# A change to a kernel

A Trainium2 kernel in raw Bass. Each change is traced through the code before it is run; then its result is given, and at the end why.

## The inputs

The reference program's inputs, by name, type and shape:

~~~text
x: float32 [2708, 512]
adj: int32 [2708, 2708]
L0_gnn_w_self: float32 [512, 512]
L0_gnn_w_neigh: float32 [512, 512]
L1_gnn_W_self: float32 [512, 512]
L1_gnn_b_self: float32 [512]
L1_gnn_W_nb: float32 [512, 512]
L1_gnn_b_nb: float32 [512]
L1_gnn_W_comb: float32 [1024, 512]
L1_gnn_b_comb: float32 [512]
L2_gnn_W_nb: float32 [512, 512]
L2_gnn_b_nb: float32 [512]
L2_gnn_W_line: float32 [512, 512]
L2_gnn_b_line: float32 [512]
L3_gnn_W: float32 [8, 512, 64]
L3_gnn_a1: float32 [8, 64]
L3_gnn_a2: float32 [8, 64]
~~~

## The kernel

This version passes the check below. Parts that the changes do not touch are left out, as marked.

~~~python
import concourse.bass as bass
from concourse import mybir
from contextlib import ExitStack
DT = mybir.dt
ALU = mybir.AluOpType
ACT = mybir.ActivationFunctionType
AX = mybir.AxisListType
RMAX = bass.bass_isa.ReduceOp.max
P = 128
N = 2708
D = 512
NT = (N + P - 1) // P
NP = NT * P
TAIL = N - (NT - 1) * P
KT = D // P
H, O = 8, 64
OC = O + 1
MC = 96
PB = D // MC
NB = (NT + PB - 1) // PB
KEEP = 64
EPS = 1e-5
H_SCALE = 2.0 ** 11
W_SCALE = 2.0 ** 8
Y_SCALE = 2.0 ** 8
UNSCALE = 1.0 / (H_SCALE * W_SCALE)
EDGE = 2.0
def pipeline(eng, stages, period=2, begin=None, until=None):
    high, low = max(l for l, _ in stages), min(l for l, _ in stages)
    first, last = period - low, NT - 2 - high
    turns = max(0, (last - first + 1) // period)
    def step(u, base):
        for lead, fn in stages:
            if isinstance(u, int):
                if 0 <= u + lead < NT:
                    fn(u + lead, (u + lead) % period)
            else:
                fn(u + lead, (base + lead) % period)
    for u in range(-high if begin is None else begin, first if until is None else until):
        step(u, u)
    if until is not None:
        return
    if turns > 0:
        with eng.Fori(first, first + (turns - 1) * period + 1, period) as u:
            for k in range(period):
                step(u + k, first + k)
    for u in range(first + turns * period, NT - low):
        step(u, u)
def inner(t, least):
    return not isinstance(t, int) or t >= least
def gnn_program(nc, x_in, adj, w_self0, w_neigh0, w_self1, b_self1, w_nb1, b_nb1, w_comb, b_comb,
                w_nb2, b_nb2, w_line2, b_line2, w3, a1, a2, out):
    ctx = ExitStack()
    with ctx:
        f32, f16, bf16, u8, i32 = DT.float32, DT.float16, DT.bfloat16, DT.uint8, DT.int32
        def sb(name, shape, dt):
            return ctx.enter_context(nc.sbuf_tensor(name, shape, dt))
        sems = {}
        def S(name):
            if name not in sems:
                sems[name] = ctx.enter_context(nc.semaphore(name))
            return sems[name]
        w_parts = nc.dram_tensor("w_parts", [5, P, 2 * KT * D], f16).ap()
        self_rows = nc.dram_tensor("self_rows", [NT, P, D], f32).ap()
        h0_row = nc.dram_tensor("h0_row", [NT, P], f32).ap()
        ratio_rows = nc.dram_tensor("ratio_rows", [H * NT, P], f32).ap()
        ratio_flat = ratio_rows.rearrange("a b -> (a b)")
        V = sb("neigh_code", [P, NT, NP], u8)
        X = sb("residual", [P, NT, D], f32)
        Yr = sb("products", [P, NT * H * OC + MC - OC], f32)
        Z = sb("arena", [P, 14080], f32)
        SMALL = sb("small", [P, 416], f32)
        def carve(region, byte, shape, dt):
            size = {f32: 4, i32: 4, f16: 2, bf16: 2, u8: 1}[dt]
            count = 1
            for n in shape:
                count *= n
            v = region[:, byte // 4: byte // 4 + (count * size + 3) // 4].bitcast(dt)
            if len(shape) == 1:
                return v
            names = "abcd"[:len(shape)]
            return v.rearrange(f"p ({' '.join(names)}) -> p {' '.join(names)}", **dict(zip(names[1:], shape[1:])))
# ... lines 83 to 85 left out
        Y = Yr[:, 0:NT * D].bitcast(f16).rearrange("p (t s n) -> p t s n", s=2, n=D)
# ... lines 87 to 97 left out
        biasC = carve(Z, 48384, [D], f32)
        biasA = carve(Z, 51200, [D], f32)
# ... lines 100 to 109 left out
        junk_v = carve(Z, 45056, [2816], bf16)
        adj_in = carve(Xf, 0, [4, N], i32)
        prob = [carve(Z, 11264 * k, [NP], f32) for k in range(3)]
        ratio = [carve(Z, 33792 + 11264 * k, [NP], f32) for k in range(2)]
        rT = carve(Z, 16384, [2, P], f32)
        ones_f = carve(Z, 17408, [P], f32)
        mean_lo = carve(Z, 18432, [D], f32)
        mean_hi = carve(Z, 20480, [D], f32)
        f1 = carve(Z, 28672, [H, NT], f32)
        f2 = carve(Z, 29376, [H, NT], f32)
        fmax = carve(Z, 30080, [2, H], f32)
        gmax = carve(Z, 30144, [2, H], f32)
        zmax = carve(Z, 30208, [H], f32)
        guard = carve(Z, 30240, [H], f32)
# ... lines 124 to 128 left out
        raw = carve(Xf, 0, [5, KT, D], f32)
        a12 = carve(Xf, 40960, [2, D], f32)
        wc = carve(Vf, 0, [2, KT, D], f32)
        wT = carve(Vf, 16384, [2, KT, D], f32)
        wP = carve(Vf, 32768, [KT, D], f32)
        parts = [carve(Vf, 40960 + 8192 * k, [2, KT, D], f16) for k in range(2)]
        bcols = carve(Vf, 57344, [KT, P], f32)
# ... lines 136 to 146 left out
        iso = carve(SMALL, 528, [NT], f32)
# ... lines 148 to 154 left out
        before = carve(SMALL, 1048, [NT + P], bf16)
        tri = carve(SMALL, 1348, [P], bf16)
        PS = ctx.enter_context(nc.psum_tensor("PS", [P, 8, D], f32))
# ... lines 158 to 161 left out
        d_neg = carve(small2, 704, [H, NT], f32)
        carry = carve(small2, 0, [2, P], bf16)
        block = ctx.enter_context(nc.Block())
        def everyone(eng, k):
            eng.drain().then_inc(S("phase"), 1)
            eng.wait_ge(S("phase"), 4 * k)
        SPLITS = [(0, 0, False), (1, 1, True), (2, 2, True), (3, 3, False), (4, 4, False)]
        MATS = {1: [1, 2], 2: [3, 4], 3: [5]}
        def parts_of(m):
            return Wt[:, 0] if m == 0 else parts[m % 2]
        def rows(k):
            return P if k < NT - 1 else TAIL
        def parity_count(t, s):
            return 8 * (t - s) + 16
        def adj_count(t, s4):
            return 4 * (t - s4) + 16
        def unit(h2, hh, jt):
            return (2 * h2 + hh) * NT + jt
        def head_col(region, h2, hh, jt):
            return region[:, :, :].rearrange("p h t -> p (h t)")[:, bass.ds(unit(h2, hh, jt), 1)]
        def wh_tile(h2, hh, jt):
            return Yr[:, bass.ds(unit(h2, hh, jt) * OC, MC)]
        def heads(eng, work, before=None, extra={}):
            def head(h2, hh):
                n = 2 * h2 + hh
                if before:
# ... lines 188 to 205 left out
        def project_dve(dve, l, part="all"):
            b0 = NT * l
            if l >= 2:
                dve.wait_ge(S("g_x"), NT * (l - 2) + 4 if part == "first tiles" else NT * (l - 1))
            def rows_of(t, s):
                return x_stage[:, s, :] if l == 0 else X[:, t, :]
            def statistics(t, s4):
                s = s4 % 2
                if l == 0:
                    dve.wait_ge(S(f"x{s4}"), adj_count(t, s4))
                if l == 1:
                    dve.wait_ge(S(f"xr{s}"), parity_count(t, s))
                    dve.scalar_tensor_tensor(tmpa[:, :], biasA[:, :], s_col[:, bass.ds(t, 1)], own0[:, t, :],
                                             ALU.mult, ALU.add).then_inc(S("p_t0"), 1)
                    dve.wait_ge(S("p_t0"), t + 1)
                    dve.scalar_tensor_tensor(X[:, t, :], tmpa[:, :], 0.0, X[:, t, :], ALU.max, ALU.add)\
                        .then_inc(S("p_x1"), 1)
                    dve.wait_ge(S("p_x1"), t + 1)
                dve.memset(spare[:, 0:1], 0.0)
                dve.bn_stats(st6[:, s, :], rows_of(t, s4)).then_inc(S("p_st"), 1)
# ... lines 226 to 241 left out
            def low_part(t, s4):
                s = s4 % 2
                dve.wait_ge(S("p_hi"), b0 + t + 1)
                if inner(t, 2):
                    dve.wait_ge(S("p_tr"), b0 + t - 1)
                dve.scalar_tensor_tensor(h_lo[:, s, :], xn[:, s, :], 0.0, h_hi[:, s, :], ALU.max, ALU.subtract)\
                    .then_inc(S("p_lo"), 1)
            def results(t, s):
                if l < 3:
                    dve.wait_ge(S("p_mm"), b0 + t + 1)
                if l == 1:
                    if inner(t, 2):
                        dve.wait_ge(S(f"own_out{s}"), parity_count(t, s) - 16)
                    dve.scalar_tensor_tensor(stage[:, s, :], PS[:, 2 + s, :], UNSCALE, biasB[:, :],
                                             ALU.mult, ALU.add).then_inc(S("p_own"), 1)
                if l == 2:
                    if inner(t, 1):
                        dve.wait_ge(S("p_q3"), t)
                    dve.scalar_tensor_tensor(tmpa[:, :], PS[:, 2 + s, :], UNSCALE, biasA[:, :],
                                             ALU.mult, ALU.add).then_inc(S("p_q1"), 1)
                    dve.wait_ge(S("p_q1"), t + 1)
                    dve.scalar_tensor_tensor(tmpb[:, :], tmpa[:, :], 0.01, tmpa[:, :], ALU.mult, ALU.max)\
                        .then_inc(S("p_q2"), 1)
                    dve.wait_ge(S("p_q2"), t + 1)
                    dve.tensor_tensor(X[:, t, :], X[:, t, :], tmpb[:, :], ALU.add).then_inc(S("p_q3"), 1)
                if l == 3:
                    dve.wait_ge(S("p_f"), 2 * t + 2)
                    r = rows(t) if isinstance(t, int) else P
                    if inner(t, 1):
                        dve.wait_ge(S("wh_sum"), t)
                    total = wh_sum.rearrange("p (h o) -> p h o", o=O)
                    dve.tensor_tensor(total[0:r], Wh[0:r, :, t, 0:O], total[0:r], ALU.add).then_inc(S("wh_sum"), 1)
                    return
                dve.wait_ge(S("p_yhi"), b0 - NT + t + 1)
                dve.scalar_tensor_tensor(Y[:, t, 1, :], PS[:, 4 + s, :], Y_SCALE * UNSCALE, Y[:, t, 0, :],
                                         ALU.mult, ALU.subtract).then_inc(S("p_free"), 1)
            stages = [(5, statistics), (4, normalise_rows), (3, low_part)]
            if l > 0:
                stages.append((-2 if l == 3 else -1, results))
            if part == "first tiles":
                pipeline(dve, stages, until=-1)
            else:
                pipeline(dve, stages, period=4 if l == 0 else 2, begin=-1 if part == "rest" else None)
        def project_act(act, l):
            b0 = NT * l
            def deviation(t, s):
                act.wait_ge(S("p_var"), b0 + t + 1)
                act.activation(sd[:, s, :], veps[:, s, :], ACT.Sqrt, scale=1.0 / H_SCALE ** 2).then_inc(S("p_sd"), 1)
            def high_part(t, s):
                act.wait_ge(S("p_xn"), b0 + t + 1)
                if inner(t, 2):
                    act.wait_ge(S("p_tr"), b0 + t - 1)
                act.activation(h_hi[:, s, :], xn[:, s, :], ACT.Relu).then_inc(S("p_hi"), 1)
            def transposed(t, s):
                act.wait_ge(S("p_tr"), b0 + t + 1)
                if inner(t, 2):
                    act.wait_ge(S("p_mm"), b0 + t - 1)
                act.activation(hT[:, s].rearrange("p a b -> p (a b)"), PS[:, s, :].bitcast(f16), ACT.Copy)\
                    .then_inc(S("p_hT"), 1)
            def results(t, s):
                act.wait_ge(S("p_mm"), b0 + t + 1)
                if l == 0:
                    act.activation(own0[:, t, :], PS[:, 2 + s, :], ACT.Copy, scale=UNSCALE).then_inc(S("p_free"), 1)
                elif l < 3:
                    act.activation(Y[:, t, 0, :], PS[:, 4 + s, :], ACT.Copy, scale=Y_SCALE * UNSCALE)\
                        .then_inc(S("p_yhi"), 1)
                else:
                    act.activation(Wh[:, :, t, 0:O], PS[:, 2 + s, :].rearrange("p (h o) -> p h o", o=O), ACT.Copy,
                                   scale=UNSCALE).then_inc(S("p_f"), 1)
                    act.activation(f1[:, :, bass.ds(t, 1)], PS[:, 4 + s, 0:H].unsqueeze(2), ACT.Copy,
                                   scale=UNSCALE).then_inc(S("p_f"), 1)
                    act.activation(f2[:, :, bass.ds(t, 1)], PS[:, 4 + s, H:2 * H].unsqueeze(2), ACT.Copy,
                                   scale=UNSCALE).then_inc(S("p_free"), 1)
            pipeline(act, [(5, deviation), (4, high_part), (1, transposed), (-1, results)])
        def project_pe(pe, l):
            b0 = NT * l
            if l == 0:
                pe.wait_ge(S("w_lo"), 1)
            else:
                pe.wait_ge(S("wt"), 16 * sum(len(MATS[k]) for k in range(1, l + 1)))
            if l == 3:
                pe.wait_ge(S("fw_lo"), 1)
            def turn(t, s):
                pe.wait_ge(S("p_lo"), b0 + t + 1)
                if inner(t, 2):
                    pe.wait_ge(S("p_hT"), b0 + t - 1)
                for part, h in enumerate((h_hi, h_lo)):
                    for k in range(KT):
                        c = part * KT + k
                        ins = pe.transpose(PS[:, s, :].bitcast(f16)[:, c * P:(c + 1) * P],
                                           h[:, s, k * P:(k + 1) * P], ident_h[:, :])
                ins.then_inc(S("p_tr"), 1)
            def products(t, s):
                pe.wait_ge(S("p_hT"), b0 + t + 1)
                if inner(t, 2):
                    pe.wait_ge(S("p_free"), b0 + t - 1)
                outs = [(PS[:, 2 + s, :], lambda part, k: Wt[:, 0, part, k, :])]
                if l in (1, 2):
                    outs.append((PS[:, 4 + s, :], lambda part, k: Wt[:, 1, part, k, :]))
                if l == 3:
                    outs.append((PS[:, 4 + s, 0:2 * H], lambda part, k: Fw[:, part, k, :]))
                for hpart, wparts in ((0, (0, 1)), (1, (0,))):
                    for k in range(KT):
                        for dst, w in outs:
                            for wpart in wparts:
                                ins = pe.matmul(dst, hT[:, s, hpart * KT + k, :], w(wpart, k),
                                                start=hpart == 0 and k == 0 and wpart == 0,
                                                stop=hpart == 1 and k == KT - 1)
                ins.then_inc(S("p_mm"), 1)
            pipeline(pe, [(2, turn), (0, products)])
        def aggregate_dve(dve, l):
            b0 = NT * (l - 1)
            def neighbours(t, s):
                if inner(t, 2):
                    dve.wait_ge(S("g_mm"), b0 + t - 1)
                dve.tensor_scalar(blk[:, s], V[:, :, bass.ts(t, P)], 2.0, None,
                                  ALU.is_ge if l == 1 else ALU.is_equal).then_inc(S("g_blk"), 1)
                if l == 2:
                    dve.tensor_scalar(V[:, :, bass.ts(t, P)], V[:, :, bass.ts(t, P)], 2.0, None, ALU.is_ge)\
                        .then_inc(S("g_v"), 1)
            def update(t, s):
                if isinstance(t, int) and t == NT - 1:
                    project_dve(dve, l + 1, "first tiles")
                dve.wait_ge(S("g_mm"), b0 + t + 1)
                if inner(t, 1):
                    dve.wait_ge(S("g_x"), b0 + t)
                if l == 1:
                    dve.wait_ge(S(f"own_in{s}"), parity_count(t, s))
                    dve.scalar_tensor_tensor(tmpa[:, :], PS[:, 6 + s, :], rdeg[:, bass.ds(t, 1)], stage[:, s, :],
                                             ALU.mult, ALU.add).then_inc(S("g_t1"), 1)
                    dve.wait_ge(S("g_t1"), b0 + t + 1)
                    dve.scalar_tensor_tensor(X[:, t, :], tmpa[:, :], 0.0, X[:, t, :], ALU.max, ALU.add)\
                        .then_inc(S("g_x"), 1)
                else:
                    dve.scalar_tensor_tensor(tmpa[:, :], PS[:, 6 + s, :], rcnt[:, bass.ds(t, 1)], biasC[:, :],
                                             ALU.mult, ALU.add).then_inc(S("g_t1"), 1)
                    dve.wait_ge(S("g_t1"), b0 + t + 1)
                    dve.scalar_tensor_tensor(tmpb[:, :], tmpa[:, :], 0.01, tmpa[:, :], ALU.mult, ALU.max)\
                        .then_inc(S("g_t2"), 1)
                    dve.wait_ge(S("g_t2"), t + 1)
                    dve.scalar_tensor_tensor(X[:, t, :], tmpb[:, :], has[:, bass.ds(t, 1)], X[:, t, :],
                                             ALU.mult, ALU.add).then_inc(S("g_x"), 1)
            if l == 2:
                dve.wait_ge(S("p_q3"), NT)
            pipeline(dve, [(1, neighbours), (-1, update)])
        def aggregate_pe(pe, l):
            b0 = NT * (l - 1)
            pe.wait_ge(S("p_free"), NT * (l + 1))
            def aggregate(t, s):
                pe.wait_ge(S("g_blk"), b0 + t + 1)
                if inner(t, 2):
                    pe.wait_ge(S("g_t1"), b0 + t - 1)
                for j in range(NT):
                    for part in range(2):
                        ins = pe.matmul(PS[:, 6 + s, :], blk[:, s, j, :], Y[:, j, part, :],
                                        start=j == 0 and part == 0, stop=j == NT - 1 and part == 1)
                ins.then_inc(S("g_mm"), 1)
            pipeline(pe, [(0, aggregate)])
        by_rows = "(t p) k -> p t k"
        @block.sync
        def _(sp):
            sp.dma_start(raw[:, 0], w_self0.rearrange(by_rows, p=P)).then_inc(S("raw0"), 16)
            def load_x(t, s4):
                if inner(t, 4):
                    sp.wait_ge(S("p_xn"), t - 3)
                if isinstance(t, int) and t == NT - 1:
                    sp.dma_start(x_stage[0:TAIL, s4, :], x_in[t * P:N, :]).then_inc(S(f"x{s4}"), 16)
                else:
                    sp.dma_start(x_stage[:, s4, :], x_in[bass.ts(t, P), :]).then_inc(S(f"x{s4}"), 16)
            pipeline(sp, [(0, load_x)], period=4)
            sp.dma_start(raw[:, 1], w_self1.rearrange(by_rows, p=P)).then_inc(S("raw1"), 16)
            sp.dma_start(wc[:, 0], w_comb[0:D, :].rearrange(by_rows, p=P)).then_inc(S("wc0"), 16)
            with nc.allow_non_contiguous_dma(reason="biases as columns"):
                sp.dma_start(bcol[:, 0, :], b_self1.rearrange("(t p) -> p t", p=P)).then_inc(S("bcol"), 16)
                sp.dma_start(bcol[:, 1, :], b_nb1.rearrange("(t p) -> p t", p=P)).then_inc(S("bcol"), 16)
            sp.dma_start(raw[:, 2], w_nb1.rearrange(by_rows, p=P)).then_inc(S("raw2"), 16)
            sp.dma_start(wc[:, 1], w_comb[D:2 * D, :].rearrange(by_rows, p=P)).then_inc(S("wc1"), 16)
            sp.dma_start(biasB[:, :], b_comb.partition_broadcast(P)).then_inc(S("biasB"), 16)
            sp.dma_start(raw[:, 3], w_line2.rearrange(by_rows, p=P)).then_inc(S("raw3"), 16)
            sp.dma_start(raw[:, 4], w_nb2.rearrange(by_rows, p=P)).then_inc(S("raw4"), 16)
            sp.dma_start(a12[:, 0, :], a1.rearrange("h o -> (h o)").partition_broadcast(P)).then_inc(S("a12"), 16)
            sp.dma_start(a12[:, 1, :], a2.rearrange("h o -> (h o)").partition_broadcast(P)).then_inc(S("a12"), 16)
            sp.wait_ge(S("w_tr"), KT)
            sp.dma_start(raw[:, 0], w_neigh0.rearrange(by_rows, p=P)).then_inc(S("raw0"), 16)
            sp.wait_ge(S("h0_sb"), 1)
            sp.dma_start(h0_row[:, :], h0T[0:NT, :]).then_inc(S("h0_dram"), 16)
            sp.wait_ge(S("h0_dram"), 16)
            sp.dma_start(h0_all[:, :], h0_row.rearrange("a b -> (a b)").partition_broadcast(P)).then_inc(S("h0_all"), 16)
            sp.wait_ge(S("w_tr"), 2 * KT)
            for k in range(KT):
                sp.dma_start(raw[:, 1, k, :].rearrange("p (h o) -> p h o", o=O),
                             w3[:, k * P:(k + 1) * P, :].rearrange("h p o -> p h o")).then_inc(S("raw1"), 16)
            for m in range(1, 6):
                sp.wait_ge(S("w_lo"), m + 1)
                sp.dma_start(w_parts[m - 1], parts_of(m).rearrange("p a b c -> p (a b c)"))\
                  .then_inc(S(f"w_out{m % 2}"), 16)
            sp.wait_ge(S("fw32"), 1)
            sp.wait_ge(S("rcols"), 1)
            def load_adj(t, s):
                if inner(t, 4):
                    sp.wait_ge(S("b_mask"), t - 3)
                    sp.wait_ge(S("b_rowsum"), t - 3)
                    sp.wait_ge(S("b_s"), t - 3)
                if isinstance(t, int) and t == NT - 1:
                    sp.dma_start(adj_in[0:TAIL, s, :], adj[t * P:N, :]).then_inc(S(f"adj{s}"), 16)
                else:
                    sp.dma_start(adj_in[:, s, :], adj[bass.ts(t, P), :]).then_inc(S(f"adj{s}"), 16)
            pipeline(sp, [(0, load_adj)], period=4)
            sp.wait_ge(S("w_out0"), 32)
            sp.wait_ge(S("w_out1"), 48)
            def load_weights(layer):
                for n, m in enumerate(MATS[layer]):
                    sp.dma_start(Wt[:, n].rearrange("p a b c -> p (a b c)"), w_parts[m - 1]).then_inc(S("wt"), 16)
            sp.wait_ge(S("phase"), 8)
            load_weights(1)
            sp.wait_ge(S("x_clear"), 1)
            def load_x1(t, s):
                if inner(t, 2):
                    sp.wait_ge(S("p_x1"), t - 1)
                if isinstance(t, int) and t == NT - 1:
                    sp.dma_start(X[0:TAIL, t, :], x_in[t * P:N, :]).then_inc(S(f"xr{s}"), 16)
                else:
                    sp.dma_start(X[:, t, :], x_in[bass.ts(t, P), :]).then_inc(S(f"xr{s}"), 16)
            def store_own(t, s):
                sp.wait_ge(S("p_own"), t + 1)
                sp.dma_start(self_rows[t], stage[:, s, :]).then_inc(S(f"own_out{s}"), 16)
            pipeline(sp, [(6, load_x1), (-1, store_own)])
            for s in range(2):
                sp.wait_ge(S(f"own_out{s}"), 16 * (NT // 2))
            def load_own(t, s):
                if inner(t, 2):
                    sp.wait_ge(S("g_t1"), t - 1)
                sp.dma_start(stage[:, s, :], self_rows[t]).then_inc(S(f"own_in{s}"), 16)
            sp.wait_ge(S("p_mm"), 2 * NT)
            load_weights(2)
            sp.dma_start(biasA[:, :], b_line2.partition_broadcast(P)).then_inc(S("bias2"), 16)
            sp.dma_start(biasC[:, :], b_nb2.partition_broadcast(P)).then_inc(S("bias2"), 16)
            pipeline(sp, [(0, load_own)])
            sp.wait_ge(S("p_mm"), 3 * NT)
            load_weights(3)
            sp.wait_ge(S("r_sb"), 2)
            sp.dma_start(ratio_rows[0:P, :], rT[:, 0, :]).then_inc(S("r_dram"), 16)
            sp.dma_start(ratio_rows[P:H * NT, :], rT[0:H * NT - P, 1, :]).then_inc(S("r_dram"), 16)
            sp.wait_ge(S("r_dram"), 32)
            for h in range(H):
                if h == 1:
                    sp.wait_ge(S("mean_ps"), 1)
                if h >= 2:
                    sp.wait_ge(S("l_relu"), NT * (h - 1))
                sp.dma_start(ratio[h % 2][:, :], ratio_flat[h * NP:(h + 1) * NP].partition_broadcast(P))\
                  .then_inc(S(f"ratio{h % 2}"), 16)
            for first, last in ((0, H - 2), (H - 2, H)):
                cols = slice(first * O, last * O)
# ... lines 495 to 524 left out
        @block.scalar
        def _(act):
            def weight_act(job, m, product):
                for k in range(KT):
                    act.wait_ge(S("w_tr"), job * KT + k + 1)
                    if k == 0 and job >= 2:
                        act.wait_ge(S("w_lo"), job - 1)
                    act.activation(wT[:, job % 2, k, :], PS[:, k % 2, :], ACT.Copy).then_inc(S("w_ev"), 1)
                src = wT[:, job % 2]
                if product:
                    for k in range(KT):
                        act.wait_ge(S("w_mm"), (m - 1) * KT + k + 1)
                        if k == 0 and m == 2:
                            act.wait_ge(S("w_lo"), m)
                        act.activation(wP[:, k, :], PS[:, 2 + k % 2, :], ACT.Copy).then_inc(S("w_pev"), 1)
                    src = wP
                    act.wait_ge(S("w_pev"), m * KT)
                else:
                    act.wait_ge(S("w_ev"), (job + 1) * KT)
                if m >= 3:
                    act.wait_ge(S(f"w_out{m % 2}"), 16 * ((m - 1) // 2))
                act.activation(parts_of(m)[:, 0], src, ACT.Copy, scale=W_SCALE).then_inc(S("w_hi"), 1)
            weight_act(*SPLITS[0])
            project_act(act, 0)
            act.wait_ge(S("h0_ps"), 1)
            act.activation(h0T[0:NT, :], PS[0:NT, 0, 0:P], ACT.Copy).then_inc(S("h0_sb"), 1)
            weight_act(*SPLITS[1])
            for job in SPLITS[2:]:
                weight_act(*job)
            act.wait_ge(S("wsum_ps"), 1)
            act.activation(biasA[:, :], PS[:, 6, :], ACT.Copy).then_inc(S("wsum"), 1)
            act.wait_ge(S("raw1"), 16 + 16 * KT)
            act.wait_ge(S("w_out1"), 32)
            act.activation(parts[1][:, 0], raw[:, 1], ACT.Copy, scale=W_SCALE).then_inc(S("w_hi"), 1)
            act.wait_ge(S("fw32"), 1)
            act.activation(Fw[:, 0], fw32[:, :, :], ACT.Copy, scale=W_SCALE).then_inc(S("fw_hi"), 1)
            everyone(act, 1)
            def row_sum(t, s4):
                act.wait_ge(S(f"adj{s4}"), adj_count(t, s4))
                if inner(t, 1):
                    act.wait_ge(S("b_rowsum"), t)
                act.activation(junk_s[:, 0:N], adj_in[:, s4, :], ACT.Copy,
                               accum_out=rowsum[:, bass.ds(t, 1)]).then_inc(S("b_rowsum"), 1)
            def mask_out(t, s4):
                s = s4 % 2
                for g in range(3):
                    n = min(8, NT - 8 * g)
                    act.wait_ge(S("b_tr"), 3 * t + g + 1)
                    if g == 0 and inner(t, 2):
                        act.wait_ge(S("b_code"), 3 * t - 3)
                    act.activation(maskT[:, s, 8 * g:8 * g + n, :].rearrange("p a b -> p (a b)"),
                                   PS[:, g, :].bitcast(bf16)[:, 0:n * P], ACT.Copy, scale=EDGE).then_inc(S("b_maskT"), 1)
            pipeline(act, [(2, row_sum), (1, mask_out)], period=4)
            everyone(act, 2)
# ... lines 579 to 585 left out
            for k in range(2):
                n = P if k == 0 else H * NT - P
                act.wait_ge(S("r_ps"), k + 1)
                act.activation(rT[0:n, k, :], PS[0:n, k, 0:P], ACT.Copy).then_inc(S("r_sb"), 1)
            act.wait_ge(S("mean_lo"), 1)
            act.activation(mean_lo[:, :], mean_lo[:, :], ACT.Exp).then_inc(S("mean_exp"), 1)
            everyone(act, 3)
            def relu(h2, hh, jt, slot):
                act.wait_ge(S("prob_free"), unit(h2, hh, jt) + (2 if isinstance(jt, int) and jt in (1, NT - 1) else 1))
                act.activation(prob[slot][:, :], ratio[hh][:, :], ACT.Relu,
                               bias=head_col(d_neg, h2, hh, jt), scale=head_col(b_exp, h2, hh, jt)).then_inc(S("l_relu"), 1)
            def elu_exp(n):
                act.wait_ge(S("l_min"), n + 1)
                slab = Wh[:, n, :, 0:O]
                act.activation(slab, slab, ACT.Exp).then_inc(S("l_exp"), 1)
            heads(act, relu, extra={NT - 2: elu_exp},
                  before=lambda h2, hh: act.wait_ge(S(f"ratio{hh}"), 16 * h2 + 16))
        @block.vector
        def _(dve):
            links = [0]
            def link(ins):
                links[0] += 1
                ins.then_inc(S("link"), 1)
                dve.wait_ge(S("link"), links[0])
            def low(m, src):
                dve.wait_ge(S("w_hi"), m + 1)
                dve.scalar_tensor_tensor(parts_of(m)[:, 1].rearrange("p a b -> p (a b)"), src.rearrange("p a b -> p (a b)"),
                                         W_SCALE, parts_of(m)[:, 0].rearrange("p a b -> p (a b)"),
                                         ALU.mult, ALU.subtract).then_inc(S("w_lo"), 1)
            low(0, wT[:, 0])
            project_dve(dve, 0)
            dve.wait_ge(S("bcol"), 32)
            dve.tensor_copy(bcols[:, :, :], bcol[:, 0, :].unsqueeze(2).to_broadcast([P, KT, P])).then_inc(S("bcols"), 1)
            dve.wait_ge(S("w_bias"), 1)
            dve.tensor_copy(bcols[:, :, :], bcol[:, 1, :].unsqueeze(2).to_broadcast([P, KT, P])).then_inc(S("bcols"), 1)
            low(1, wP)
            dve.wait_ge(S("a12"), 32)
            dve.wait_ge(S("raw1"), 16 + 16 * KT)
            for a in range(2):
                for k in range(KT):
                    link(dve.tensor_tensor(fw_tmp[:, :], raw[:, 1, k, :], a12[:, a, :], ALU.mult))
                    link(dve.tensor_reduce(fw32[:, k, a * H:(a + 1) * H],
                                           fw_tmp[:, :].rearrange("p (h o) -> p h o", o=O), AX.X, ALU.add))
            dve.sem_inc(S("fw32"), 1)
            dve.wait_ge(S("raw0"), 32)
            link(dve.tensor_reduce(rsum4[:, :], raw[:, 0], AX.X, ALU.add))
            dve.tensor_copy(rcols[:, :, :], rsum4[:, :].unsqueeze(2).to_broadcast([P, KT, P])).then_inc(S("rcols"), 1)
            low(2, wP)
            dve.wait_ge(S("w_bias"), 2)
            dve.wait_ge(S("biasB"), 16)
            dve.scalar_tensor_tensor(biasB[:, :], PS[:, 7, :], 1.0, biasB[:, :], ALU.mult, ALU.add).then_inc(S("bias1"), 1)
            low(3, wT[:, 1])
            low(4, wT[:, 0])
            low(5, raw[:, 1])
            dve.wait_ge(S("fw_hi"), 1)
            dve.scalar_tensor_tensor(Fw[:, 1], fw32[:, :, :], W_SCALE, Fw[:, 0], ALU.mult, ALU.subtract)\
                .then_inc(S("fw_lo"), 1)
            everyone(dve, 1)
            def neighbour_sum(t, s4):
                if inner(t, 1):
                    dve.wait_ge(S("b_s"), t)
                else:
                    dve.wait_ge(S("h0_all"), 16)
                dve.scalar_tensor_tensor(junk_v[:, 0:N], adj_in[:, s4, :], 1.0, h0_all[:, 0:N], ALU.mult, ALU.mult,
                                         accum_out=s_col[:, bass.ds(t, 1)]).then_inc(S("b_s"), 1)
            def make_mask(t, s4):
                s = s4 % 2
                dve.wait_ge(S(f"adj{s4}"), adj_count(t, s4))
                if inner(t, 2):
                    dve.wait_ge(S("b_tr"), 3 * t - 3)
                dve.tensor_scalar(mask[:, s, 0:N], adj_in[:, s4, :], 0.0, None, ALU.is_gt).then_inc(S("b_mask"), 1)
            def counts_out(t, s4):
                dve.wait_ge(S("b_count"), t + 1)
                dve.tensor_copy(deg[:, bass.ds(t, 1)], PS[:, 7, P:P + 1])
                dve.tensor_scalar_min(carry[:, s4 % 2, :], PS[:, 7, 0:P], KEEP + 1.0).then_inc(S("b_carry"), 1)
            def code_out(t, s4):
                s = s4 % 2
                for g in range(3):
                    n = min(8, NT - 8 * g)
                    b = 3 + 2 * ((s + g) % 2)
                    dve.wait_ge(S("b_cum"), 3 * t + g + 1)
                    dve.scalar_tensor_tensor(
                        V[:, 8 * g:8 * g + n, bass.ts(t, P)],
                        PSf[:, b * D:b * D + n * P].rearrange("p (a b) -> p a b", b=P),
                        KEEP + 0.5, maskT[:, s, 8 * g:8 * g + n, :], ALU.is_gt, ALU.add)\
                        .then_inc(S("b_code"), 1)
            pipeline(dve, [(0, counts_out), (2, make_mask), (0, code_out), (1, neighbour_sum)], period=4)
            dve.wait_ge(S("b_rowsum"), NT)
            dve.wait_ge(S("b_s"), NT)
            dve.wait_ge(S("b_carry"), NT)
            link(dve.scalar_tensor_tensor(s_col[:, :], rowsum[:, :], 0.0, s_col[:, :], ALU.is_gt, ALU.mult))
            link(dve.tensor_scalar(rdeg[:, :], deg[:, :], 1.0, Y_SCALE, ALU.max, ALU.mult))
            link(dve.reciprocal(rdeg[:, :], rdeg[:, :]))
            link(dve.tensor_scalar(rcnt[:, :], deg[:, :], float(KEEP), 1.0, ALU.min, ALU.max))
            link(dve.tensor_scalar(rcnt[:, :], rcnt[:, :], Y_SCALE, None, ALU.mult))
            link(dve.reciprocal(rcnt[:, :], rcnt[:, :]))
            link(dve.tensor_scalar(has[:, :], deg[:, :], 0.0, None, ALU.is_gt))
            link(dve.tensor_scalar(iso[:, :], has[:, :], -1.0, 1.0, ALU.mult, ALU.add))
            everyone(dve, 2)
            dve.memset(X[:, NT - 1, :], 0.0).then_inc(S("x_clear"), 1)
            project_dve(dve, 1)
            aggregate_dve(dve, 1)
            dve.wait_ge(S("bias2"), 32)
            project_dve(dve, 2, "rest")
            aggregate_dve(dve, 2)
            link(dve.memset(Wh[:, :, :, O:OC], 1.0))
# ... lines 692 to 711 left out
            link(dve.tensor_scalar(d_neg[:, :, :], dexp[:, :, :], -1.0, None, ALU.mult))
            dve.wait_ge(S("mean_ps"), 1)
            dve.tensor_scalar(mean_hi[:, :], PS[:, 2, :], 1.0 / N, 0.0, ALU.mult, ALU.max).then_inc(S("mean_hi"), 1)
            dve.tensor_scalar(mean_lo[:, :], PS[:, 2, :], 1.0 / N, 0.0, ALU.mult, ALU.min).then_inc(S("mean_lo"), 1)
            dve.wait_ge(S("mean_exp"), 1)
            dve.wait_ge(S("mean_hi"), 1)
            link(dve.scalar_tensor_tensor(mean_lo[:, :], mean_lo[:, :], -1.0, mean_hi[:, :], ALU.add, ALU.add))
            for t in range(NT):
                dve.scalar_tensor_tensor(X[:, t, :], mean_lo[:, :], iso[:, t:t + 1], X[:, t, :],
                                         ALU.mult, ALU.add).then_inc(S("x_iso"), 1)
            dve.wait_ge(S("x_iso"), NT)
            everyone(dve, 3)
            def masked(h2, hh, jt, slot):
                dve.wait_ge(S("l_relu"), unit(h2, hh, jt) + 1)
                dve.scalar_tensor_tensor(prob[slot][:, :], prob[slot][:, :], head_col(d_neg, h2, hh, jt),
                                         V[:, jt, :], ALU.subtract, ALU.mult).then_inc(S("l_prob"), 1)
            def normalise(n):
                for b in range(NB):
                    g = min(PB, NT - PB * b)
                    sums = PS[:, b, 0:g * MC].rearrange("p (a c) -> p a c", c=MC)
                    den = h0col[:, PB * b:PB * b + g]
                    if b == 0:
                        dve.wait_ge(S("prob_free"), NT * (n + 1) + 3)
                        if inner(n, 1):
                            dve.wait_ge(S("l_norm"), NB * n)
                    dve.tensor_scalar(den.unsqueeze(2), sums[:, :, O:OC], 1e-37, None, ALU.max)\
                        .then_inc(S("l_den"), 1)
                    dve.wait_ge(S("l_den"), NB * n + b + 1)
                    dve.reciprocal(den, den).then_inc(S("l_rden"), 1)
                    dve.wait_ge(S("l_rden"), NB * n + b + 1)
                    dve.tensor_tensor(Wh[:, n, PB * b:PB * b + g, 0:O], sums[:, :, 0:O],
                                      den.unsqueeze(2).to_broadcast([P, g, O]), ALU.mult).then_inc(S("l_norm"), 1)
            def positive(n):
                dve.wait_ge(S("l_norm"), NB * (n + 1))
                slab = Wh[:, n, :, 0:O]
                xh = X[:, :, bass.ts(n, O)]
                dve.scalar_tensor_tensor(xh, slab, 0.0, xh, ALU.max, ALU.add).then_inc(S("l_pos"), 1)
                dve.tensor_scalar(slab, slab, 0.0, None, ALU.min).then_inc(S("l_min"), 1)
            def finish(n):
                dve.wait_ge(S("l_exp"), n + 1)
                dve.wait_ge(S("l_pos"), n + 1)
                xh = X[:, :, bass.ts(n, O)]
                dve.scalar_tensor_tensor(xh, Wh[:, n, :, 0:O], -1.0, xh, ALU.add, ALU.add).then_inc(S("l_x"), 1)
            heads(dve, masked, extra={0: normalise, 2: positive, NT - 2: finish})
        @block.tensor
        def _(pe):
            pe.wait_ge(S("ident"), 3)
            def weight_pe(job, m, product):
                pe.wait_ge(S(f"raw{job}"), 16)
                for k in range(KT):
                    n = job * KT + k
                    if n >= 2:
                        pe.wait_ge(S("w_ev"), n - 1)
                    for o in range(KT):
                        ins = pe.transpose(PS[:, k % 2, o * P:(o + 1) * P], raw[:, job, o, k * P:(k + 1) * P],
                                           ident_f[:, :])
                    ins.then_inc(S("w_tr"), 1)
                if product:
                    pe.wait_ge(S("w_ev"), (job + 1) * KT)
                    pe.wait_ge(S(f"wc{m - 1}"), 16)
                    for k in range(KT):
                        q = (m - 1) * KT + k
                        if q >= 2:
                            pe.wait_ge(S("w_pev"), q - 1)
                        for c in range(KT):
                            ins = pe.matmul(PS[:, 2 + k % 2, :], wT[:, job % 2, c, k * P:(k + 1) * P], wc[:, m - 1, c, :],
                                            start=c == 0, stop=c == KT - 1)
                        ins.then_inc(S("w_mm"), 1)
                    pe.wait_ge(S("bcols"), m)
                    for c in range(KT):
                        ins = pe.matmul(PS[:, 7, :], bcols[:, c, :], wc[:, m - 1, c, :],
                                        start=m == 1 and c == 0, stop=m == 2 and c == KT - 1)
                    ins.then_inc(S("w_bias"), 1)
            weight_pe(*SPLITS[0])
            project_pe(pe, 0)
            pe.wait_ge(S("p_h0"), NT)
            pe.transpose(PS[0:NT, 0, 0:P], h0col[:, :], ident_f[:, :]).then_inc(S("h0_ps"), 1)
            pe.wait_ge(S("h0_sb"), 1)
# ... lines 790 to 792 left out
            for c in range(KT):
                ins = pe.transpose(PS[:, 6, c * P:(c + 1) * P], rcols[:, c, :], ident_f[:, :])
            ins.then_inc(S("wsum_ps"), 1)
            everyone(pe, 1)
            pe.wait_ge(S("cst"), 2)
            def mask_turn(t, s4):
                s = s4 % 2
                pe.wait_ge(S("b_mask"), t + 1)
                for g in range(3):
                    if inner(t, 1):
                        pe.wait_ge(S("b_maskT"), 3 * t - 2 + g)
                    for c in range(min(8, NT - 8 * g)):
                        j = 8 * g + c
                        ins = pe.transpose(PS[:, g, :].bitcast(bf16)[:, c * P:(c + 1) * P],
                                           mask[:, s, j * P:(j + 1) * P], ident_b[:, :])
                    ins.then_inc(S("b_tr"), 1)
            def tile_counts(t, s4):
                s = s4 % 2
# ... lines 811 to 853 left out
            def attend(h2, hh, jt, slot):
                pe.wait_ge(S("l_prob"), unit(h2, hh, jt) + 1)
                for i in range(NT):
                    b, c = i // PB, (i % PB) * MC
                    first = isinstance(jt, int) and jt == 0 and c == 0
                    if first and (not isinstance(h2, int) or 2 * h2 + hh >= 1):
                        pe.wait_ge(S("l_norm"), NB * (2 * h2 + hh - 1) + b + 1)
                    ins = pe.matmul(PS[:, b, c:c + MC], prob[slot][:, i * P:(i + 1) * P], wh_tile(h2, hh, jt),
                                    start=first, stop=False, skip_group_check=True)
                ins.then_inc(S("prob_free"), 1)
            heads(pe, attend)
_INS = ["x", "adj", "L0_gnn_w_self", "L0_gnn_w_neigh", "L1_gnn_W_self", "L1_gnn_b_self", "L1_gnn_W_nb",
        "L1_gnn_b_nb", "L1_gnn_W_comb", "L1_gnn_b_comb", "L2_gnn_W_nb", "L2_gnn_b_nb", "L2_gnn_W_line",
        "L2_gnn_b_line", "L3_gnn_W", "L3_gnn_a1", "L3_gnn_a2"]
def kernel(**inputs):
# ... lines 869 to 873 left out
    for name in _INS:
        a = np.ascontiguousarray(inputs[name])
        arrays[f"in_{name}"] = a
        args.append(nc.dram_tensor(f"in_{name}", a.shape, mybir.dt.from_np(a.dtype), kind="ExternalInput").ap())
    args.append(nc.dram_tensor("out_x", (N, D), mybir.dt.float32, kind="ExternalOutput").ap())
# ... lines 879 to 882 left out
~~~

## The check

Each version is built for the chip and then run in the instruction-level simulator with its race detector on. The run must end, and the outputs must be finite and agree with the reference within bounds. A version can fail by a data race, a semaphore race, a deadlock, NaN or inf, wrong values, a read of memory that it has not written, or a refusal by the build. The simulator fills memory that was never written with NaN and refuses most reads of bytes that still belong to an earlier tile.

## Change 1, to the kernel above

~~~diff
--- before.py
+++ after.py
@@ -113,8 +113,8 @@
         ratio = [carve(Z, 33792 + 11264 * k, [NP], f32) for k in range(2)]
         rT = carve(Z, 16384, [2, P], f32)
         ones_f = carve(Z, 17408, [P], f32)
-        mean_lo = carve(Z, 18432, [D], f32)
-        mean_hi = carve(Z, 20480, [D], f32)
+        mean_lo = biasC
+        mean_hi = biasA
         f1 = carve(Z, 28672, [H, NT], f32)
         f2 = carve(Z, 29376, [H, NT], f32)
         fmax = carve(Z, 30080, [2, H], f32)
@@ -165,8 +165,9 @@
         def everyone(eng, k):
             eng.drain().then_inc(S("phase"), 1)
             eng.wait_ge(S("phase"), 4 * k)
-        SPLITS = [(0, 0, False), (1, 1, True), (2, 2, True), (3, 3, False), (4, 4, False)]
-        MATS = {1: [1, 2], 2: [3, 4], 3: [5]}
+        SPLITS = [(0, 0, 0), (1, 1, 1), (2, 3, 2), (3, 4, 0), (4, 5, 0)]
+        MATRIX = [m for _, m, _ in SPLITS]
+        MATS = {1: [1, 3], 2: [4, 5], 3: [2]}
         def parts_of(m):
             return Wt[:, 0] if m == 0 else parts[m % 2]
         def rows(k):
@@ -214,7 +215,7 @@
                 if l == 0:
                     dve.wait_ge(S(f"x{s4}"), adj_count(t, s4))
                 if l == 1:
-                    dve.wait_ge(S(f"xr{s}"), parity_count(t, s))
+                    dve.wait_ge(S(f"xr{s4}"), adj_count(t, s4))
                     dve.scalar_tensor_tensor(tmpa[:, :], biasA[:, :], s_col[:, bass.ds(t, 1)], own0[:, t, :],
                                              ALU.mult, ALU.add).then_inc(S("p_t0"), 1)
                     dve.wait_ge(S("p_t0"), t + 1)
@@ -246,7 +247,8 @@
                     dve.wait_ge(S("p_tr"), b0 + t - 1)
                 dve.scalar_tensor_tensor(h_lo[:, s, :], xn[:, s, :], 0.0, h_hi[:, s, :], ALU.max, ALU.subtract)\
                     .then_inc(S("p_lo"), 1)
-            def results(t, s):
+            def results(t, s4):
+                s = s4 % 2
                 if l < 3:
                     dve.wait_ge(S("p_mm"), b0 + t + 1)
                 if l == 1:
@@ -281,7 +283,7 @@
             if part == "first tiles":
                 pipeline(dve, stages, until=-1)
             else:
-                pipeline(dve, stages, period=4 if l == 0 else 2, begin=-1 if part == "rest" else None)
+                pipeline(dve, stages, period=4 if l < 2 else 2, begin=-1 if part == "rest" else None)
         def project_act(act, l):
             b0 = NT * l
             def deviation(t, s):
@@ -431,12 +433,13 @@
             for k in range(KT):
                 sp.dma_start(raw[:, 1, k, :].rearrange("p (h o) -> p h o", o=O),
                              w3[:, k * P:(k + 1) * P, :].rearrange("h p o -> p h o")).then_inc(S("raw1"), 16)
-            for m in range(1, 6):
+            for m in (1, 2, 3):
                 sp.wait_ge(S("w_lo"), m + 1)
                 sp.dma_start(w_parts[m - 1], parts_of(m).rearrange("p a b c -> p (a b c)"))\
                   .then_inc(S(f"w_out{m % 2}"), 16)
             sp.wait_ge(S("fw32"), 1)
             sp.wait_ge(S("rcols"), 1)
+            sp.wait_ge(S("w_tr"), 5 * KT)
             def load_adj(t, s):
                 if inner(t, 4):
                     sp.wait_ge(S("b_mask"), t - 3)
@@ -452,20 +455,23 @@
             def load_weights(layer):
                 for n, m in enumerate(MATS[layer]):
                     sp.dma_start(Wt[:, n].rearrange("p a b c -> p (a b c)"), w_parts[m - 1]).then_inc(S("wt"), 16)
-            sp.wait_ge(S("phase"), 8)
-            load_weights(1)
+            sp.wait_ge(S("b_mask"), NT)
             sp.wait_ge(S("x_clear"), 1)
             def load_x1(t, s):
-                if inner(t, 2):
-                    sp.wait_ge(S("p_x1"), t - 1)
+                if inner(t, 4):
+                    sp.wait_ge(S("p_x1"), t - 3)
                 if isinstance(t, int) and t == NT - 1:
                     sp.dma_start(X[0:TAIL, t, :], x_in[t * P:N, :]).then_inc(S(f"xr{s}"), 16)
                 else:
                     sp.dma_start(X[:, t, :], x_in[bass.ts(t, P), :]).then_inc(S(f"xr{s}"), 16)
-            def store_own(t, s):
+            def store_own(t, s4):
+                s = s4 % 2
                 sp.wait_ge(S("p_own"), t + 1)
                 sp.dma_start(self_rows[t], stage[:, s, :]).then_inc(S(f"own_out{s}"), 16)
-            pipeline(sp, [(6, load_x1), (-1, store_own)])
+            pipeline(sp, [(6, load_x1), (-1, store_own)], period=4, until=-2)
+            sp.wait_ge(S("phase"), 8)
+            load_weights(1)
+            pipeline(sp, [(6, load_x1), (-1, store_own)], period=4, begin=-2)
             for s in range(2):
                 sp.wait_ge(S(f"own_out{s}"), 16 * (NT // 2))
             def load_own(t, s):
@@ -485,7 +491,7 @@
             sp.wait_ge(S("r_dram"), 32)
             for h in range(H):
                 if h == 1:
-                    sp.wait_ge(S("mean_ps"), 1)
+                    sp.wait_ge(S("x_iso"), NT)
                 if h >= 2:
                     sp.wait_ge(S("l_relu"), NT * (h - 1))
                 sp.dma_start(ratio[h % 2][:, :], ratio_flat[h * NP:(h + 1) * NP].partition_broadcast(P))\
@@ -528,17 +534,17 @@
                 for k in range(KT):
                     act.wait_ge(S("w_tr"), job * KT + k + 1)
                     if k == 0 and job >= 2:
-                        act.wait_ge(S("w_lo"), job - 1)
+                        act.wait_ge(S("w_lo"), MATRIX[job - 2] + 1)
                     act.activation(wT[:, job % 2, k, :], PS[:, k % 2, :], ACT.Copy).then_inc(S("w_ev"), 1)
                 src = wT[:, job % 2]
                 if product:
                     for k in range(KT):
-                        act.wait_ge(S("w_mm"), (m - 1) * KT + k + 1)
-                        if k == 0 and m == 2:
-                            act.wait_ge(S("w_lo"), m)
+                        act.wait_ge(S("w_mm"), (product - 1) * KT + k + 1)
+                        if k == 0 and product == 2:
+                            act.wait_ge(S("w_lo"), MATRIX[1] + 1)
                         act.activation(wP[:, k, :], PS[:, 2 + k % 2, :], ACT.Copy).then_inc(S("w_pev"), 1)
                     src = wP
-                    act.wait_ge(S("w_pev"), m * KT)
+                    act.wait_ge(S("w_pev"), product * KT)
                 else:
                     act.wait_ge(S("w_ev"), (job + 1) * KT)
                 if m >= 3:
@@ -549,13 +555,16 @@
             act.wait_ge(S("h0_ps"), 1)
             act.activation(h0T[0:NT, :], PS[0:NT, 0, 0:P], ACT.Copy).then_inc(S("h0_sb"), 1)
             weight_act(*SPLITS[1])
+            act.wait_ge(S("raw1"), 16 + 16 * KT)
+            act.activation(parts_of(2)[:, 0], raw[:, 1], ACT.Copy, scale=W_SCALE).then_inc(S("w_hi"), 1)
             for job in SPLITS[2:]:
                 weight_act(*job)
+            for m in (4, 5):
+                act.wait_ge(S("w_lo"), m + 1)
+                act.dma_start(w_parts[m - 1], parts_of(m).rearrange("p a b c -> p (a b c)"))\
+                   .then_inc(S(f"w_out{m % 2}"), 16)
             act.wait_ge(S("wsum_ps"), 1)
             act.activation(biasA[:, :], PS[:, 6, :], ACT.Copy).then_inc(S("wsum"), 1)
-            act.wait_ge(S("raw1"), 16 + 16 * KT)
-            act.wait_ge(S("w_out1"), 32)
-            act.activation(parts[1][:, 0], raw[:, 1], ACT.Copy, scale=W_SCALE).then_inc(S("w_hi"), 1)
             act.wait_ge(S("fw32"), 1)
             act.activation(Fw[:, 0], fw32[:, :, :], ACT.Copy, scale=W_SCALE).then_inc(S("fw_hi"), 1)
             everyone(act, 1)
@@ -619,6 +628,7 @@
             dve.wait_ge(S("w_bias"), 1)
             dve.tensor_copy(bcols[:, :, :], bcol[:, 1, :].unsqueeze(2).to_broadcast([P, KT, P])).then_inc(S("bcols"), 1)
             low(1, wP)
+            low(2, raw[:, 1])
             dve.wait_ge(S("a12"), 32)
             dve.wait_ge(S("raw1"), 16 + 16 * KT)
             for a in range(2):
@@ -630,13 +640,12 @@
             dve.wait_ge(S("raw0"), 32)
             link(dve.tensor_reduce(rsum4[:, :], raw[:, 0], AX.X, ALU.add))
             dve.tensor_copy(rcols[:, :, :], rsum4[:, :].unsqueeze(2).to_broadcast([P, KT, P])).then_inc(S("rcols"), 1)
-            low(2, wP)
+            low(3, wP)
             dve.wait_ge(S("w_bias"), 2)
             dve.wait_ge(S("biasB"), 16)
             dve.scalar_tensor_tensor(biasB[:, :], PS[:, 7, :], 1.0, biasB[:, :], ALU.mult, ALU.add).then_inc(S("bias1"), 1)
-            low(3, wT[:, 1])
-            low(4, wT[:, 0])
-            low(5, raw[:, 1])
+            low(4, wT[:, 1])
+            low(5, wT[:, 0])
             dve.wait_ge(S("fw_hi"), 1)
             dve.scalar_tensor_tensor(Fw[:, 1], fw32[:, :, :], W_SCALE, Fw[:, 0], ALU.mult, ALU.subtract)\
                 .then_inc(S("fw_lo"), 1)
@@ -672,6 +681,7 @@
             pipeline(dve, [(0, counts_out), (2, make_mask), (0, code_out), (1, neighbour_sum)], period=4)
             dve.wait_ge(S("b_rowsum"), NT)
             dve.wait_ge(S("b_s"), NT)
+            dve.memset(X[:, NT - 1, :], 0.0).then_inc(S("x_clear"), 1)
             dve.wait_ge(S("b_carry"), NT)
             link(dve.scalar_tensor_tensor(s_col[:, :], rowsum[:, :], 0.0, s_col[:, :], ALU.is_gt, ALU.mult))
             link(dve.tensor_scalar(rdeg[:, :], deg[:, :], 1.0, Y_SCALE, ALU.max, ALU.mult))
@@ -682,7 +692,6 @@
             link(dve.tensor_scalar(has[:, :], deg[:, :], 0.0, None, ALU.is_gt))
             link(dve.tensor_scalar(iso[:, :], has[:, :], -1.0, 1.0, ALU.mult, ALU.add))
             everyone(dve, 2)
-            dve.memset(X[:, NT - 1, :], 0.0).then_inc(S("x_clear"), 1)
             project_dve(dve, 1)
             aggregate_dve(dve, 1)
             dve.wait_ge(S("bias2"), 32)
@@ -716,15 +725,14 @@
             dve.wait_ge(S("mean_exp"), 1)
             dve.wait_ge(S("mean_hi"), 1)
             link(dve.scalar_tensor_tensor(mean_lo[:, :], mean_lo[:, :], -1.0, mean_hi[:, :], ALU.add, ALU.add))
-            for t in range(NT):
-                dve.scalar_tensor_tensor(X[:, t, :], mean_lo[:, :], iso[:, t:t + 1], X[:, t, :],
-                                         ALU.mult, ALU.add).then_inc(S("x_iso"), 1)
-            dve.wait_ge(S("x_iso"), NT)
             everyone(dve, 3)
             def masked(h2, hh, jt, slot):
                 dve.wait_ge(S("l_relu"), unit(h2, hh, jt) + 1)
                 dve.scalar_tensor_tensor(prob[slot][:, :], prob[slot][:, :], head_col(d_neg, h2, hh, jt),
                                          V[:, jt, :], ALU.subtract, ALU.mult).then_inc(S("l_prob"), 1)
+                if isinstance(h2, int) and (h2, hh) == (0, 0):
+                    dve.scalar_tensor_tensor(X[:, jt, :], mean_lo[:, :], iso[:, bass.ds(jt, 1)], X[:, jt, :],
+                                             ALU.mult, ALU.add).then_inc(S("x_iso"), 1)
             def normalise(n):
                 for b in range(NB):
                     g = min(PB, NT - PB * b)
@@ -743,6 +751,8 @@
                                       den.unsqueeze(2).to_broadcast([P, g, O]), ALU.mult).then_inc(S("l_norm"), 1)
             def positive(n):
                 dve.wait_ge(S("l_norm"), NB * (n + 1))
+                if not inner(n, 1):
+                    dve.wait_ge(S("x_iso"), NT)
                 slab = Wh[:, n, :, 0:O]
                 xh = X[:, :, bass.ts(n, O)]
                 dve.scalar_tensor_tensor(xh, slab, 0.0, xh, ALU.max, ALU.add).then_inc(S("l_pos"), 1)
@@ -768,19 +778,19 @@
                     ins.then_inc(S("w_tr"), 1)
                 if product:
                     pe.wait_ge(S("w_ev"), (job + 1) * KT)
-                    pe.wait_ge(S(f"wc{m - 1}"), 16)
+                    pe.wait_ge(S(f"wc{product - 1}"), 16)
                     for k in range(KT):
-                        q = (m - 1) * KT + k
+                        q = (product - 1) * KT + k
                         if q >= 2:
                             pe.wait_ge(S("w_pev"), q - 1)
                         for c in range(KT):
-                            ins = pe.matmul(PS[:, 2 + k % 2, :], wT[:, job % 2, c, k * P:(k + 1) * P], wc[:, m - 1, c, :],
+                            ins = pe.matmul(PS[:, 2 + k % 2, :], wT[:, job % 2, c, k * P:(k + 1) * P], wc[:, product - 1, c, :],
                                             start=c == 0, stop=c == KT - 1)
                         ins.then_inc(S("w_mm"), 1)
-                    pe.wait_ge(S("bcols"), m)
+                    pe.wait_ge(S("bcols"), product)
                     for c in range(KT):
-                        ins = pe.matmul(PS[:, 7, :], bcols[:, c, :], wc[:, m - 1, c, :],
-                                        start=m == 1 and c == 0, stop=m == 2 and c == KT - 1)
+                        ins = pe.matmul(PS[:, 7, :], bcols[:, c, :], wc[:, product - 1, c, :],
+                                        start=product == 1 and c == 0, stop=product == 2 and c == KT - 1)
                     ins.then_inc(S("w_bias"), 1)
             weight_pe(*SPLITS[0])
             project_pe(pe, 0)
~~~

### Trace

**Step 1. The hunks.**
- `mean_lo = biasC`, `mean_hi = biasA`: move from Z 18432 and 20480 to Z 48384..50432 and 51200..53248.
- `SPLITS`, `MATRIX`, `MATS`: matrices renumbered; w3 becomes m=2.
- `statistics`, `results`, `pipeline(dve)` for l=1: period 4, semaphores xr0..xr3, slot `s4 % 2`.
- SP: stores parts 1..3 only, adds `w_tr >= 5*KT`.
- SP: tiles 0..3 of X load before phase 8; `load_x1` and `store_own` use period 4.
- SP: ratio for h=1 waits `x_iso`.
- ACT: `weight_act` waits by `MATRIX` and `product`; w3's high part earlier; parts 4 and 5 stored from ACT's queue.
- DVE: `low` order, `x_clear` memset earlier, the X/iso update moved into `masked`, `positive` waits `x_iso`.
- - PE: `wc`, `w_pev`, `bcols` indexed by `product`.

**Step 2. Matrix numbering.** Old m=2 (nb1) is now 3, line2 is 4, nb2 is 5, w3 is 2. `MATS = {1: [1, 3], 2: [4, 5], 3: [2]}` matches, and the lengths stay 2, 2, 1, so the `wt` counts 32, 64, 80 stand. DVE calls `low` for 0,1,2,3,4,5, so `w_hi >= m+1` and `w_lo >= m+1` still number the calls. ACT makes high parts in the order 0,1,2,3,4,5 too.

**Step 3. Is a wT or wP slot overwritten too early?** Job 2 writes wT[0] after `w_lo >= MATRIX[0]+1 = 1`, job 3 writes wT[1] after 2, job 4 writes wT[0] after `MATRIX[2]+1 = 4`. The PE readers of wT in jobs 1 and 2 end before ACT passes `w_mm`, at 4 and 8. wP's second use waits `w_lo >= 2`, which is `low(1, wP)`. `low(4, wT[:, 1])` is job 3 and `low(5, wT[:, 0])` is job 4. Slots agree.

**Step 4. Is there a cycle over parts?** m=2 uses parts[0] first, with no predecessor. m=3 needs `w_out1 >= 16`, the store of m=1, which SP issues after w3's loads; those need only `w_tr >= 8`. m=4 needs `w_out0 >= 16`, the store of m=2 after `w_lo >= 3`. m=5 needs `w_out1 >= 32`, the store of m=3 after `w_lo >= 4`. DVE reaches `low(3)` after fw32, rcols and `bcols`, none of which waits for ACT beyond w_hi. No cycle. The two queues that add to w_out0 and w_out1 do so in turn: m=4's store follows the wait for 16, and m=5's follows the wait for 32, so no partial counts mix.

**Step 5. Does adj overwrite raw too early?** adj_in spans bytes 0..43328 of Xf, over raw 0..4 and part of a12. Readers: raw[1] with w3, by ACT and by `low(2)`, covered by `w_lo >= 3` inside the wait for 4; a12 and raw[1] by `fw32`; raw[0] by `rcols`; all transposes by `w_tr >= 20`. There are exactly 20 increments. This is ordered.

**Step 6. V against the stores of parts 4 and 5.** parts lie in Vf at 40960..57344, and `code_out` writes V there from t=0. ACT issues the two stores before `everyone(act, 1)`; the Trainium skill's DMA page says only the full semaphore count shows that a DMA has landed, and a drain empties an engine. The printed wait for `w_out0 >= 32` and `w_out1 >= 48` is SP's, after the adj pipeline. No printed line orders these reads before code_out(0). The earlier text likewise had no printed wait for m=4 and m=5 before V is written, only an earlier place on SP's queue, which is not completion order by the skill. The fourth party to `phase` is in lines left out (495 to 524), so a wait there cannot be ruled in or out. The suspicion remains open: a possible race, with parts 4 and 5 now on a second queue.

**Step 7. Early X loads.** X tiles 0..3 are bytes 0..8192, inside adj slot 0. SP waits `b_mask >= 22` and `x_clear`; the memset follows `b_rowsum >= 22` and `b_s >= 22`. All three reader sets have finished. The memset of tile 21, 43008..45056, touches the last 320 bytes of slot 3, whose last tile is 19; its mask read is ordered through b_tr and b_count, its other reads by the two waits. The load of tile 21 comes after `x_clear`.

**Step 8. Period 4 in layer 1.** SP's first call runs u=-6..-3, loading t=0..3 into xr0..xr3. The second starts at u=-2 with t=4, waiting `p_x1 >= 1`. `adj_count(4, 0)` is 32, matching two increments on xr0; t=21 gives s4=1, 96, matching t=1,5,9,13,17,21. DVE: first=5, last=15, two turns at u=5 and 9, then 13 to 22. SP: first=5, last=14, two turns, then 13 on. `s = s4 % 2` keeps stage and own_out on parity, so `parity_count` stands; t=21 stores make 11 per parity.

**Step 9. Does SP's order deadlock with DVE's?** DVE's statistics(v+5) needs SP turn v-1, preceded by store_own(v-3), which needs results done in DVE turn v-2. load(u+6) needs p_x1 through tile u+2, DVE turn u-3. Both point backwards. The stop for phase 8 lies after four loads that need no phase.

**Step 10. mean buffers.** biasA's last reader is layer 2 `results`, biasC's is layer 2 `update`; both are DVE, with p_q1 and g_t1 waited before `mean_ps`. Both new places lie in ratio[1], 45056..56320. SP writes ratio[1] for h=1 only after `x_iso >= NT`, after every read of mean_lo. ratio[0] ends at 45056, and prob ends at 33792.

**Step 11. Does x_iso reach 22?** It is raised in `masked` for `(h2, hh) == (0, 0)` with h2 an int. Part of `heads` is left out; `attend` distinguishes int h2 for head 0 when it omits `l_norm`, so head 0 is written with an int h2. Head 0 needs ratio0 alone, issued before SP's stop, so no cycle. jt may be a register, and `bass.ds(jt, 1)` handles that. `positive(0)` waits `x_iso >= NT` before changing X, and runs in head 1 by `extra`. mean_lo is linked before use.

**Step 12. PE products.** `product` is 1 and 2, so wc0/wc1, `bcols`, and the start/stop flags on bank 7 are as before; w_pev totals 4 and 8.

**Step 13. Weighing.** Renumbering, counts, slots and the new X and mean lifetimes close. The one open place is step 6, V against stores of parts 4 and 5 from ACT. The explicit waits around other same-queue dependent DMAs (`h0_dram`, `r_dram`, `own_out`) show that the kernel does not lean on queue order elsewhere, which makes an ordering wait among the left-out lines plausible but unproved. The riskiest new access otherwise is the early X load, closed by `sp.wait_ge(S("x_clear"), 1)`. The forecast is a pass, with a data race on V as the main alternative.

Verdict before the run: it passes the check (chance of passing: 62 in 100).

### Result

The version failed with a data race.

~~~text
RaceCondition: Single-core race (core 0)
WRITE(neigh_code) without proper synchronization with prior op READ(neigh_code) that updates w_out0 to 32, but this WRITE only waited on w_out0 >= 16. The prior op is SDMA packets on HWDGE queue of Activation (qActDynamicHW) engines 0,1,2,3,4,5,6,7,8,9,10,11,12,13,14,15 (#0 on engine 0).
Prior Instruction I-709 : ACT DMACopy wait:S[w_lo]>=5 out=[dt.float16@w_parts_set+1572864:[[4096, 128], [1, 4096]]] in=[dt.float16@neigh_code_set+20480:[[30976, 128], [1, 4096]]] queue=qActDynamicHW mode=Copy oob_is_err=True cce_op=AluOpType.bypass single_packet=False ant_dge_precooked=True  update:S[w_out0]+=16
Current Instruction I-2190 : DVE TensorScalarPtr wait:S[b_cum]>=2 out=[dt.uint8@neigh_code_set+22528:[[61952, 128], [2816, 8], [1, 128]]] in=[dt.float32@PS_set+2560:[[4096, 128], [1, 1024]], 64.5, dt.bfloat16@arena_set+6656:[[28160, 128], [1, 1024]]] op0=AluOpType.is_gt reverse0=False op1=AluOpType.add reverse1=False apply_transpose=False is_tensor_scalar_addr=False is_scalar_tensor_tensor=True is_tensor_tensor_scan=False negate_second_output=False  update:S[b_code]++1
~~~

## Trying a fix

Step 6 found this fault. I-709 is ACT's store of m=4, raising w_out0 to 32; I-2190, code_out's g=1 write, knew only 16. The m=5 store has the same gap on w_out1. Both counts must be complete before phase 1, which releases all V writers.

~~~diff
--- before.py
+++ after.py
@@ -568,4 +568,6 @@
             act.wait_ge(S("fw32"), 1)
             act.activation(Fw[:, 0], fw32[:, :, :], ACT.Copy, scale=W_SCALE).then_inc(S("fw_hi"), 1)
+            act.wait_ge(S("w_out0"), 32)
+            act.wait_ge(S("w_out1"), 48)
             everyone(act, 1)
             def row_sum(t, s4):
~~~

The totals are 32 on w_out0 and 48 on w_out1, and ACT already held 16 and 32 before issuing its own stores, so neither wait needs anything past phase 1 and no cycle forms. The phase barrier carries completion to DVE before code_out. The risk left is a second fault in the early X loads, the moved mean buffers or the x_iso update in masked, partly hidden by left-out lines. A pass is more likely than not. Chance of passing: 83 in 100.

The patched version passed the check.

The run confirms that waits for both full counts ahead of phase 1 close the race; it did not test the `w_out1` wait alone, and the patched version was not run on a chip. The fault is cured, with more order than needed: `row_sum`, `make_mask` and PE's mask work also wait, and that overlap with the stores goes. DVE could wait just before `code_out(0)` instead.

## Why change 1 failed

The deciding rule, from the Trainium skill's DMA page, is that only the full count shows a DMA done; ACT's drain does not supply it. Before the change, the stores preceded the adj loads on SP's queue. Within one ring a later packet's write follows an earlier packet's read, so full adj counts covered them. A chip has the same unordered pair and could store corrupted weights.

The trace in hindsight. Step 6 found the exact pair, then step 13 let it go: "makes an ordering wait among the left-out lines plausible but unproved". A wait elsewhere in the kernel is no evidence of one here. No printed line of ACT or DVE waited for the full counts before `code_out`.

Step 6 also equated the two versions, calling the earlier protection "only an earlier place on SP's queue, which is not completion order by the skill". Queue place alone is not completion, but the stores and the 128-row adj loads both used all 16 engines, and in each ring the later write follows the earlier read. DVE waits for the full adj counts, so the place did protect the stores. That link was lost by moving queues.

The pair on part 5 named there is likewise unordered in the printed code; the message reports only part 4, and the patched version orders both.

Step 13 also drew too much from the waits on `h0_dram`, `r_dram` and `own_out`. Each guards a read of what an earlier DMA wrote, which a ring does not order, so they do not show that the kernel never leans on ring order for an overwrite after a read.

Step 4 says that w3's loads need only `w_tr >= 8`. SP also waits for `h0_sb` and `h0_dram` ahead of them; neither closes a cycle, so this slip did not decide the result. The counts in steps 7 and 8 recount correctly.

To carry over. When a DMA moves to another issuing queue, list each later overwrite of its source that was ordered only by the DMA's place on the old queue. Before that overwrite, look for a wait on the moved DMA's own full count, or on the full count of a later DMA that uses all of its rings on the new queue.
